# Masked latent attention followed by a top-two routed expert feed-forward

A Trainium2 kernel in raw Bass, and a series of changes to it. Each change is traced through the code, then its result is given.

The kernel runs 32 batches of latent cross-attention, software-pipelined over the engines, and then an expert feed-forward over NT = 63 tiles of 128 routed rows. Matrix operands are split into a high and a low FP16 part, and PE sums three of the four partial products in PSUM. In the feed-forward PE transposes a tile, ACT and DVE split it and apply the gated SiLU, PE may transpose an activation half through `aP`, and Pool adds the weighted result into `out` by indirect DMA. Expert weights are split ahead of their tiles; places 4 to 7 go through `wsp` in DRAM and are reloaded by SP into one of four slots. Ordering across engines is by explicit semaphores, whose counts are mostly computed from the tile, batch and half indices.

## The inputs

The reference program's inputs, by name, type and shape:

~~~text
x: float32 [32, 112, 256]
ctx_1024: float32 [32, 375, 256]
mask_BxS2_bk0: bool [32, 375]
g_xattn: float32 [1]
g_ffn: float32 [1]
L0_xattn_kv_gate: float32 []
L0_xattn_gamma_media: float32 [256]
L0_xattn_beta_media: float32 [256]
L0_xattn_gamma_lat: float32 [256]
L0_xattn_beta_lat: float32 [256]
L0_xattn_Wq: float32 [256, 512]
L0_xattn_Wk: float32 [256, 512]
L0_xattn_Wv: float32 [256, 512]
L0_xattn_Wout: float32 [512, 256]
L0_ffn_conf_w: float32 [8, 256]
L0_ffn_conf_b: float32 [8]
L0_ffn_gate_w: float32 [8, 1024, 256]
L0_ffn_up_w: float32 [8, 1024, 256]
L0_ffn_down_w: float32 [8, 256, 1024]
L0_ffn_wealth: float32 [8]
~~~

## The kernel

This version passes the check below. Parts that the changes do not touch are left out, as marked.

~~~python
from contextlib import ExitStack
import concourse.bass as bass
from concourse import mybir
F32 = mybir.dt.float32
F16 = mybir.dt.float16
BF16 = mybir.dt.bfloat16
I32 = mybir.dt.int32
U8 = mybir.dt.uint8
ALU = mybir.AluOpType
ACT = mybir.ActivationFunctionType
AX = mybir.AxisListType
P = 128
B, S, D = 32, 112, 256
SC = 375
CJ, CP = 3, 125
KD = D // P
H, DH = 8, 64
INNER = H * DH
MB = INNER // P
NK = SC + S + 1
QC = NK
TC = NK + S
KC = 4
KR = NK // KC
E, I = 8, 1024
IB = I // P
SCALE = DH ** -0.5
EPS = 1e-5
NEG = -1e30
PQ, PZ, PK, PV_, NPIECE = 0, 2, 4, 4 + MB, 4 + MB + KC
PRO = 2 + NPIECE
QB = MB // 2
SLOT_PIECES = {0: [PQ, PQ + 1], 2: [PK, PK + 1], 3: [PK + 2], 4: [PK + 3, PV_], 5: [PV_ + 1], 6: [PV_ + 2], 7: [PV_ + 3]}
SLOTS = 4
LN_MAX = D ** 0.5
TOP = 2.0 ** 14
P_TOP = 2.0 ** 12
TOK = B * S
PAIRS = B // 2
PADT = -(-(2 * S + P - 1) // P)
CAP = TOK + PADT * P - 2 * S
NT = (2 * TOK + E * (P - 1)) // P
XROWS = E * CAP + P
XW = D + 2
WCOL = 3 * KD * I
WG, WU, WD = 0, KD * I, 2 * KD * I
PIECES = 6
PCOL = WCOL // PIECES
AHEAD = 4
assert AHEAD * P * E <= 2 * (TOK - 8 * S)
RELOADS = 4
TURNED = (0, 1)
X_TOP = 2.0 ** 10
A_TOP = 2.0 ** -21
SPAN = 5
assert all(SPAN * p < -(-2 * (TOK - 8 * S) * p // (E * P)) for p in range(1, E))
ORDER = (0, 1, 2, 3, 4, 5, 6, 7)
QUADS = B // 4
RCHAIN = 20
QUAD_AT = {(1, 2): (1, 1, 0), (1, 4): (0, 1, 0), (1, 5): (0, 0, 2), (1, 6): (1, 0, 0), (1, 7): (1, 0, 0),
           (2, 2): (1, 1, 0), (2, 4): (0, 1, 0), (2, 5): (0, 0, 2), (2, 6): (1, 0, 0), (2, 7): (1, 0, 0),
           (3, 2): (1, 1, 0), (3, 4): (0, 1, 0), (3, 5): (0, 0, 2), (3, 6): (1, 0, 0)}
ECHAIN = 6
SPLIT_SQ = {(B - 1, h): (h,) for h in range(PIECES)}
SPLIT_AT = {(B - 1, 7): (0, 1), (B, 0): (2,), (B, 1): (3,), (B, 2): (4,), (B, 6): (5,)}
ORDER_AT = {2: (0, 1, 2), 4: (3, 4, 5), 5: (6, 7, 8), 6: (9, 10, 11)}
LAST_QUAD_AT = {(3, 2): (1, 1, 0), (3, 3): (2, 0, 0), (3, 4): (1, 1, 0)}
QUAD_STEPS = {1: 0, 2: 7, 3: 14}
PAIR_AT = {(B - 1, 5): (0, 1, 2, 3), (B - 1, 6): (4, 5, 6, 7, 8), (B - 1, 7): (9, 10, 11, 12, 13),
# ... lines 70 to 72 left out
def build(nc, x, ctxt, mask, scal, lnw, wqkv, wout, confw, confbw, wffn, out):
    xs = nc.dram_tensor("routed_rows", (XROWS, XW), F32).ap()
    wsp = nc.dram_tensor("split_experts", (E - SLOTS, P, 2, WCOL), F16).ap()
    ctx = ExitStack()
    with ctx:
        def sem(name):
            return ctx.enter_context(nc.semaphore(name))
        def sb(name, shape, dt, stack=ctx):
            return stack.enter_context(nc.sbuf_tensor(name, shape, dt))
        def psum(name, shape, stack):
            return stack.enter_context(nc.psum_tensor(name, shape, F32))
# ... lines 84 to 111 left out
        t_exp_i = sb("t_exp_i", [1, 64], I32)
        t_row_i = sb("t_row_i", [1, 64], I32)
        reg_off = sb("reg_off", [1, E], F32)
        padrows = sb("padrows", [P, XW], F32)
        first_f = sb("first_f", [1, AHEAD], F32)
        first_i = sb("first_i", [1, AHEAD], I32)
        xt = [sb(f"xt{i}", [P, XW], F32) for i in range(AHEAD)]
        x1 = [sb(f"x1_{i}", [S, D], F32) for i in range(2)]
        filled = sb("filled", [S, E], F32)
        first_pref = sb("first_pref", [S, E], F32)
        tok_id = sb("tok_id", [S, 4], F32)
        zrow = sb("zrow", [S, 4, 2, XW], F32)
        lg = sb("lg", [S, 4, E], F32)
# ... lines 125 to 230 left out
        uP = [psum(f"uP{i}", [P, 512], ppb) for i in range(2)]
        aP = psum("aP", [P, 512], ppb)
        ppb.close()
        pb.close()
        s_carry = sem("s_carry")
        s_wld = [sem(f"s_wld{i}") for i in range(4)]
        s_cld, s_const, s_ident, s_pad0 = sem("s_cld"), sem("s_const"), sem("s_ident"), sem("s_pad0")
        s_squares, s_lnkv, s_bound, s_small, s_sch, s_fit = sem("s_squares"), sem("s_lnkv"), sem("s_bound"), sem("s_small"), sem("s_sch"), sem("s_fit")
        s_wsplit, s_wready, s_gate, s_dconst = sem("s_wsplit"), sem("s_wready"), sem("s_gate"), sem("s_dconst")
        s_xc = [sem(f"s_xc{i}") for i in range(2)]
        s_mask = [sem(f"s_mask{i}") for i in range(2)]
        s_xres = [sem(f"s_xres{i}") for i in range(2)]
        s_x1st = [sem(f"s_x1st{i}") for i in range(2)]
# ... lines 244 to 254 left out
        s_scat = [sem(f"s_scat{i}") for i in range(2)]
        s_raw = [sem(f"s_raw{i}") for i in range(PIECES)]
        s_rawp = [sem(f"s_rawp{i}") for i in range(PIECES)]
        s_esq, s_bnd, s_ech, s_epow, s_esc = sem("s_esq"), sem("s_bnd"), sem("s_ech"), sem("s_epow"), sem("s_esc")
        s_whi, s_wlo, s_wput, s_there = sem("s_whi"), sem("s_wlo"), sem("s_wput"), sem("s_there")
        s_order, s_padr, s_tab, s_tabch, s_padw = [sem(n) for n in ("s_order", "s_padr", "s_tab", "s_tabch", "s_padw")]
        s_xt = [sem(f"s_xt{i}") for i in range(4)]
        s_xtp, s_xthi, s_xtlo, s_gu, s_silu, s_act = [sem(n) for n in (
            "s_xtp", "s_xthi", "s_xtlo", "s_gu", "s_silu", "s_act")]
        s_at, s_athi, s_atlo, s_down, s_yw, s_add = [sem(n) for n in (
            "s_at", "s_athi", "s_atlo", "s_down", "s_yw", "s_add")]
        def need(eng, semaphore, count):
            if not isinstance(count, int) or count > 0:
                eng.wait_ge(semaphore, count)
        def apart(eng):
            eng.sem_inc(s_carry, 1)
        def holds(b, lo, hi):
            return lo <= b <= hi if isinstance(b, int) else True
# ... lines 273 to 278 left out
        def turned(t, i):
            return t * len(TURNED) + TURNED.index(i) + 1
        def in_place(p):
            return min(p, SLOTS)
        def constant(place, c):
            if isinstance(place, int):
                return consts[:, place, c:c + 1]
            return consts[:, bass.ds(place, 1), c:c + 1].rearrange("p e c -> p (e c)")
        def piece_cols(c):
            return slice(c * PCOL, (c + 1) * PCOL)
        block = ctx.enter_context(nc.Block())
        @block.sync
        def _(sp):
            def load_rows(b, p):
                need(sp, s_z, b - 1)
                need(sp, s_max, H * (b - 4) + 2)
                apart(sp)
                bb = bass.ds(b, 1)
                sp.dma_start(xc[p][:, :, :], ctxt[bb, :, :].rearrange("a (p j) d -> (a p) j d", j=CJ)).then_inc(s_xc[p], 16)
                sp.dma_start(xl[p][:, :], x[bb, :, :].rearrange("a s d -> (a s) d")).then_inc(s_xc[p], 16)
            def load_mask(b, p):
                need(sp, s_madd, b - 1)
                apart(sp)
                sp.dma_start(mraw[p][:, :], mask[bass.ds(b, 1), :].to_broadcast([S, SC])).then_inc(s_mask[p], 16)
            def load_residual(b, p):
                need(sp, s_x1, b - 1)
                apart(sp)
                sp.dma_start(xres[p][:, :], x[bass.ds(b, 1), :, :].rearrange("a s d -> (a s) d")).then_inc(s_xres[p], 16)
            def store_x1(b, p):
                sp.wait_ge(s_x1, b + 1)
                apart(sp)
                sp.dma_start(out[bass.ds(b * S, S), :], x1[p][:, :]).then_inc(s_x1st[p], 16)
            def turn_of(b, p):
                if holds(b, 0, B - 1):
                    load_rows(b, p)
                if holds(b, 1, B):
                    load_mask(b - 1, 1 - p)
                if holds(b, 4, B + 3):
                    load_residual(b - 4, p)
                if holds(b, 5, B + 4):
                    store_x1(b - 5, 1 - p)
            def load_raw(p):
                e = sp.value_load(order_i[0:1, p:p + 1], min_val=0, max_val=E - 1)
                for c in range(PIECES):
                    need(sp, s_wlo, (p - 1) * PIECES + c + 1)
                    sp.dma_start(raw[:, piece_cols(c)],
                                 wffn[bass.ds(e, 1), :, piece_cols(c)].rearrange("a p c -> (a p) c")).then_inc(s_raw[c], 16)
            sp.sem_inc(s_there, 16 * RELOADS * SLOTS)
            for b in range(8):
                turn_of(b, b % 2)
            with sp.Fori(4, B // 2) as g:
                for k in range(2):
                    turn_of(g * 2 + k, k)
            for b in range(B, B + 2):
                turn_of(b, b % 2)
            sp.wait_ge(s_order, 1)
            sp.wait_ge(s_wready, 2)
            load_raw(0)
            for b in range(B + 2, B + 4):
                turn_of(b, b % 2)
            def load_place(n):
                step_ = WCOL // RELOADS
                for c in range(RELOADS):
                    sp.dma_start(W2[:, n % SLOTS, :, c * step_:(c + 1) * step_],
                                 wsp[n - SLOTS, :, :, c * step_:(c + 1) * step_]).then_inc(s_there, 16)
                sp.wait_ge(s_there, 16 * RELOADS * (n + 1))
            sp.wait_ge(s_padr, 1)
            for e in range(E):
                r = sp.value_load(pad_row_i[0:1, e:e + 1], min_val=0, max_val=E * CAP - PADT * P)
                sp.dma_start(xs[bass.ds(r, PADT * P), :].rearrange("(j p) w -> p j w", p=P),
                             padrows[:, :].unsqueeze(1).to_broadcast([P, PADT, XW])).then_inc(s_padw, 16)
            load_raw(1)
            turn_of(B + 4, 0)
            sp.wait_ge(s_tab, 1)
            for n in range(SLOTS, E):
                last = sp.value_load(tile_end_i[0:1, n - SLOTS:n - SLOTS + 1], min_val=0, max_val=NT)
                sp.wait_ge(s_wput, 16 * (n - SLOTS + 1))
                sp.wait_ge(s_down, last + 1)
                apart(sp)
                load_place(n)
# ... lines 359 to 361 left out
        def _(pool):
            nc.gpsimd.memset(ident[:, :], 0.0).then_inc(s_ident, 1)
            nc.gpsimd.memset(ones[:, :], 1.0).then_inc(s_ident, 1)
            nc.gpsimd.memset(minus_half[:, :], -0.5)
            for i in range(2):
# ... lines 367 to 370 left out
            for i in range(2):
                nc.gpsimd.memset(madd[i][:, SC:NK - 1], 0.0)
                nc.gpsimd.memset(madd[i][:, NK - 1:NK], NEG)
            nc.gpsimd.memset(padrows[:, :], 0.0).then_inc(s_ident, 1)
            nc.gpsimd.iota(iot[:, :], pattern=[[1, 64]], base=0, channel_multiplier=1)
            nc.gpsimd.iota(iot2[:, 0, :, :], pattern=[[1, E], [0, E]], base=0, channel_multiplier=0)
            nc.gpsimd.iota(iot2[:, 1, :, :], pattern=[[0, E], [1, E]], base=0, channel_multiplier=0).then_inc(s_ident, 1)
            pool.wait_ge(s_ident, 4)
            nc.gpsimd.affine_select(out=ident[:, :], in_=ident[:, :], compare_op=ALU.not_equal, fill=1.0,
                                    base=0, pattern=[[-1, P]], channel_multiplier=1)
            nc.gpsimd.affine_select(out=earlier[:, :], in_=ones[0:S, 0:S], compare_op=ALU.is_gt, fill=0.0,
                                    base=0, pattern=[[1, S]], channel_multiplier=-1).then_inc(s_const, 1)
            pool.wait_ge(s_dconst, 1)
            pool.dma_start(xs[E * CAP:E * CAP + P, :], padrows[:, :]).then_inc(s_pad0, 16)
            pool.dma_start(out[TOK:TOK + P, :], padrows[:, 0:D]).then_inc(s_pad0, 16)
            def rstd(b):
                chain = [0]
                def link(ins):
                    chain[0] += 1
                    ins.then_inc(s_rch, 1)
                    pool.wait_ge(s_rch, b * 7 + chain[0])
                    apart(pool)
                pool.wait_ge(s_mv, b + 1)
                need(pool, s_z, b)
                apart(pool)
                link(nc.gpsimd.tensor_scalar(rs_t[:, :], mv[:, :, 1], EPS, None, ALU.add))
                link(nc.gpsimd.tensor_tensor(rs[:, :], rs_t[:, :], minus_half[:, 0:4], ALU.pow))
                lat = rs[:, 3:4]
                link(nc.gpsimd.tensor_tensor(rs_t[:, 0:1], mv[:, 3, 1:2], lat, ALU.mult))
                link(nc.gpsimd.tensor_scalar(rs_t[:, 1:2], rs_t[:, 0:1], lat, EPS, ALU.mult, ALU.add))
                link(nc.gpsimd.tensor_tensor(rs_t[:, 2:3], rs_t[:, 1:2], minus_half[:, 0:1], ALU.pow))
                link(nc.gpsimd.tensor_tensor(lat, lat, rs_t[:, 2:3], ALU.mult))
                link(nc.gpsimd.tensor_tensor(shift[:, :], mv[:, :, 0], rs[:, :], ALU.mult))
                nc.gpsimd.tensor_scalar(shift[:, :], shift[:, :], -1.0, None, ALU.mult).then_inc(s_rstd, 1)
            def rows_lo(b, p):
                pool.wait_ge(s_zhi, b + 1)
                apart(pool)
                nc.gpsimd.tensor_tensor(zTs[p][:, 1, :, :], zT[:, :, :], zTs[p][:, 0, :, :], ALU.subtract).then_inc(s_zsplit, 1)
            def mask_bias(b, p):
                pool.wait_ge(s_mask[p], load_count(b, p, 16))
# ... lines 411 to 422 left out
            def expert_pow(p):
                pool.wait_ge(s_ech, p * ECHAIN + 2)
                apart(pool)
                nc.gpsimd.tensor_tensor(epow[:, :], ebound[:, :], minus_half[:, 0:3], ALU.pow).then_inc(s_epow, 1)
            def load_raw(p, some):
                e = pool.value_load(order_i[0:1, p:p + 1], min_val=0, max_val=E - 1)
                for c in some:
                    pool.wait_ge(s_wlo, (p - 1) * PIECES + c + 1)
                    apart(pool)
                    pool.dma_start(raw[:, piece_cols(c)],
                                   wffn[bass.ds(e, 1), :, piece_cols(c)].rearrange("a p c -> (a p) c")).then_inc(s_rawp[c], 16)
# ... lines 434 to 451 left out
            def load_count(b, p, step):
                return (b // 2 + 1) * step if isinstance(b, int) else (b - p) * (step // 2) + step
            def load_tile(t, k):
                early = isinstance(t, int) and t < AHEAD
                row = pool.value_load(first_i[0:1, t:t + 1] if early else t_row_i[0:1, t:t + 1] if isinstance(t, int) else t_row_i[0:1, bass.ds(t, 1)],
                                      min_val=0, max_val=E * CAP)
                pool.dma_start(xt[k][:, :], xs[bass.ds(row, P), :]).then_inc(s_xt[k], 16)
            def body(b, g, q):
                p = g % 2
                quad = g == 3 and holds(b, 7, B - 1)
                if holds(b, 0, B - 2):
                    mask_bias(b + 1, 1 - p)
                if holds(b, 0, B - 3):
                    rows_lo(b + 2, p)
                if holds(b, 0, B - 4):
                    rstd(b + 3)
                if b == B - 1:
                    scatter(q - 1, 0)
                if b == B:
                    scatter(QUADS - 2, 1)
                    pool.wait_ge(s_order, 1)
                    pool.wait_ge(s_scat[0], 64 * (QUADS - 2))
                    pool.wait_ge(s_scat[1], 64 * (QUADS - 2))
                    for t in range(AHEAD):
                        load_tile(t, t)
                if holds(b, 1, B):
                    rstd1(b - 1)
                if b == B - 1:
                    expert_pow(0)
                if b == B:
                    scatter_pair(QUADS - 1, 0)
                if isinstance(b, int) and b == B + 1:
                    scatter_pair(QUADS, 1)
                if quad and b < B - 1:
                    scatter(q - 1, 0)
                if g == 0 and holds(b, 8, B - 1):
                    scatter(q - 2, 1)
            rstd(0)
            pool.wait_ge(s_sch, 3)
            nc.gpsimd.tensor_tensor(small[:, :], bound[:, :], minus_half[:, 0:5], ALU.pow).then_inc(s_small, 1)
            rstd(1)
            mask_bias(0, 0)
            rows_lo(0, 0)
            rstd(2)
            rows_lo(1, 1)
            for b in range(B + 2):
                body(b, b % 4, b // 4)
            def add_tile(t, k):
                pool.wait_ge(s_yw, t + 1)
                apart(pool)
                pool.indirect_dma_start(out[:, :], bass.IndirectOffsetOnAxis(ap=xt[k][:, D:D + 1].bitcast(I32), axis=0),
                                        ysb[k % 2][:, :], None, compute_op=ALU.add).then_inc(s_add, 16)
            def step(t, k):
                if holds(t, 2, NT):
                    pool.wait_ge(s_add, t * 16 - 16)
                    apart(pool)
                if holds(t, AHEAD - 2, NT - 3):
                    load_tile(t + 2, (k + 2) % 4)
                p = t // SPAN + 1
                if p < E and t % SPAN == 3:
                    expert_pow(p)
                if holds(t, 1, NT):
                    add_tile(t - 1, (k - 1) % 4)
                if p < E - 1 and t % SPAN == 4:
                    load_raw(p + 1, range(0, 3))
                if 2 <= p < E and t % SPAN == 0:
                    load_raw(p, range(3, PIECES))
            pool.wait_ge(s_tab, 1)
            pool.wait_ge(s_scat[0], 64 * QUADS)
            pool.wait_ge(s_scat[1], 64 * QUADS)
            pool.wait_ge(s_pad0, 32)
            pool.wait_ge(s_x1st[0], 16 * PAIRS)
            pool.wait_ge(s_x1st[1], 16 * PAIRS)
            for t in range(3):
                step(t, t % 4)
            for t in range(3, NT + 1):
                step(t, t % 4)
            pool.wait_ge(s_add, 16 * NT)
        @block.scalar
        def _(act):
            act.dma_start(scal_sb[:, :], scal[0:1, :].to_broadcast([P, 3])).then_inc(s_cld, 16)
            act.dma_start(lnv[:, :, :], lnw[:, :, :]).then_inc(s_cld, 16)
            act.dma_start(confT[:, :, :], confw[:, :, :]).then_inc(s_cld, 16)
            act.dma_start(confb[:, :, :].rearrange("p a e -> p (a e)"), confbw[0:1, :].to_broadcast([S, 2 * E])).then_inc(s_cld, 16)
            for i in range(3):
                act.dma_start(wr[:, i, :], wqkv[i, :, :]).then_inc(s_wld[i], 16)
            act.dma_start(wr[:, 3, :], wout[:, :]).then_inc(s_wld[3], 16)
            act.wait_ge(s_cld, 64)
            nc.scalar.activation(gates[:, :], scal_sb[:, 0:2], ACT.Tanh).then_inc(s_gate, 1)
            act.wait_ge(s_lnkv, 1)
            nc.scalar.activation(lnsq[:, 0:2, :], lnv[:, 0:4:2, :], ACT.Square, scale=LN_MAX, accum_out=sq[:, 4:5])
            nc.scalar.activation(lnsq[:, 2:4, :], lnv[:, 1:4:2, :], ACT.Square, accum_out=sq[:, 5:6])
            nc.scalar.activation(lnsq[:, 4, :], lnkv[:, 0, :], ACT.Square, scale=LN_MAX, accum_out=sq[:, 6:7])
            nc.scalar.activation(lnsq[:, 5, :], lnkv[:, 1, :], ACT.Square, accum_out=sq[:, 7:8])
            for i in range(4):
                act.wait_ge(s_wld[i], 16)
                last = nc.scalar.activation(wsq[:, i, :], wr[:, i, :], ACT.Square, accum_out=sq[:, i:i + 1])
            last.then_inc(s_squares, 1)
            def weights_hi(i):
                act.wait_ge(s_fit, 1)
                nc.scalar.activation(ws[:, 0, i, :], wr[:, i, :], ACT.Copy, scale=fit[:, i:i + 1]).then_inc(s_wsplit, 1)
            def norm_rows(b, p, part):
                if part == 0:
                    act.wait_ge(s_rstd, b + 1)
                    need(act, s_piece, 0 if isinstance(b, int) and b == 0 else zseq(b - 1, KD - 1) + 1)
                    for i in range(2):
                        nc.scalar.activation(z[0:CP, i, :], xc[p][:, i, :], ACT.Identity, bias=shift[0:CP, i:i + 1], scale=rs[0:CP, i:i + 1])
                else:
                    nc.scalar.activation(z[0:CP, 2, :], xc[p][:, 2, :], ACT.Identity, bias=shift[0:CP, 2:3], scale=rs[0:CP, 2:3])
                    nc.scalar.activation(z[0:S, 3, :], xl[p][:, :], ACT.Identity, bias=shift[0:S, 3:4], scale=rs[0:S, 3:4]).then_inc(s_z, 1)
            def rows_out(b):
                need(act, s_zsplit, b)
                if isinstance(b, int) and b == 0:
                    act.wait_ge(s_fit, 2)
                for k in range(KD):
                    act.wait_ge(s_piece, zseq(b, k) + 1)
                    nc.scalar.activation(zT[:, k, 0:SC], fP[k][:, 0:SC], ACT.Identity,
                                         bias=lnv[:, 1, k:k + 1], scale=lnv[:, 0, k:k + 1]).then_inc(s_phi, 1)
            def rows_hi(b, p):
                act.wait_ge(s_plo, zseq(b, KD - 1) + 1)
                nc.scalar.activation(zTs[p][:, 0, :, :], zT[:, :, :], ACT.Copy).then_inc(s_zhi, 1)
            def piece_hi(b, p, n):
                act.wait_ge(s_piece, seq(b - 1, n) + 1)
# ... lines 575 to 582 left out
            def exps(b, p, h):
                n = b * H + h
                act.wait_ge(s_max, n + 1)
                need(act, s_pt, n - 1)
                nc.scalar.activation(pr[h % 2][:, :], ms[h % 2][:, :], ACT.Exp, bias=nmax[p][:, h:h + 1], scale=-1.0,
# ... lines 588 to 669 left out
            def expert_hi(p, c):
                if c == 0:
# ... lines 672 to 674 left out
                    if p > SLOTS:
                        act.wait_ge(s_wput, 16 * (p - SLOTS))
                nc.scalar.activation(W2[:, in_place(p), 0, piece_cols(c)], raw[:, piece_cols(c)], ACT.Copy,
                                     scale=escale[:, c // 2:c // 2 + 1]).then_inc(s_whi, 1)
            def put_place(p):
                act.wait_ge(s_wlo, (p + 1) * PIECES)
                act.dma_start(wsp[p - SLOTS, :, :, :], W2[:, SLOTS, :, :]).then_inc(s_wput, 16)
            for part in range(2):
                norm_rows(0, 0, part)
            weights_hi(0)
            rows_out(0)
            weights_hi(1)
            rows_hi(0, 0)
            for i in range(2, 4):
                weights_hi(i)
            for part in range(2):
                norm_rows(1, 1, part)
            for n in range(NPIECE):
                if n == PZ:
                    rows_out(1)
                    rows_hi(1, 1)
                elif n != PZ + 1:
                    piece_hi(0, 0, n)
# ... lines 698 to 701 left out
            def place_of(t):
                return 0 if t < 3 else act.value_load(t_exp_i[0:1, t:t + 1], min_val=0, max_val=E - 1)
            def tile_hi(t, q):
                act.wait_ge(s_xtp, t + 1)
                nc.scalar.activation(xT[q][:, 0, :, :], xP, ACT.Copy, scale=X_TOP).then_inc(s_xthi, 1)
            def silu(t, i, place):
                act.wait_ge(s_gu, t * 2 + (i + 1))
                need(act, s_act, (t - 1) * 2 + (i + 1))
                nc.scalar.activation(sg[i][:, :], gP[i][:, :], ACT.Silu, scale=constant(place, 0)).then_inc(s_silu, 1)
            def act_hi(t, q, i):
                if i in TURNED:
                    act.wait_ge(s_at, turned(t, i))
                else:
                    act.wait_ge(s_act, t * 2 + (i + 1))
                need(act, s_down, t)
                src = aP if i in TURNED else act_h[i]
                nc.scalar.activation(aT[q][i][:, 0, :, :].rearrange("p m s -> p (m s)"), src[:, :], ACT.Copy).then_inc(s_athi, 1)
            def step(t, k):
                q = k % 2
                if t < NT:
                    if t == 3:
                        act.wait_ge(s_tab, 1)
                    place = place_of(t)
                    silu(t, 0, place)
                if t > 0:
                    act_hi(t - 1, 1 - q, 1)
                if t < NT - 1:
                    tile_hi(t + 1, 1 - q)
                if t < NT:
                    if 0 not in TURNED:
                        act_hi(t, q, 0)
                    silu(t, 1, place)
                    if 0 in TURNED:
                        act_hi(t, q, 0)
                p, j = t // SPAN + 1, t % SPAN
                if p < E:
                    if j < 3:
                        for c in (2 * j, 2 * j + 1):
                            expert_squares(p, c)
                    else:
                        for c in range((j - 3) * 3, (j - 2) * 3):
                            expert_hi(p, c)
                if SLOTS < p <= E and j == 0:
                    put_place(p - 1)
# ... lines 746 to 749 left out
        def _(dve):
            dve.wait_ge(s_ident, 4)
            nc.vector.tensor_copy(turn[:, :], iot[0:1, :])
            nc.vector.tensor_tensor(before[:, :, :], iot2[:, 1, :, :], iot2[:, 0, :, :], ALU.is_le)
            nc.vector.tensor_scalar(reg_off[:, :], iot[0:1, 0:E], float(CAP), None, ALU.mult)
            for g in range(4):
                nc.vector.tensor_scalar(tok_id[:, g:g + 1], iot[0:S, 0:1], float(g * S), None, ALU.add)
            nc.vector.tensor_scalar(padrows[:, D:D + 1].bitcast(I32), iot[:, 0:1], float(TOK), None, ALU.add).then_inc(s_dconst, 1)
            for e in range(E):
                nc.vector.memset(filled[:, e:e + 1], float(e * CAP))
# ... lines 760 to 844 left out
            def link(ins):
                chain[0] += 1
                ins.then_inc(s_route, 1)
# ... lines 848 to 952 left out
            def tlink(ins):
                tchain[0] += 1
                ins.then_inc(s_tabch, 1)
                dve.wait_ge(s_tabch, tchain[0])
# ... lines 957 to 959 left out
            def expert_bound(p, sums):
                dve.wait_ge(s_bnd, p + 1)
                elink(p, 1, nc.vector.tensor_reduce(ebound[:, :], sums[:, 0:PIECES].rearrange("p (m c) -> p m c", c=2), AX.X, ALU.add))
                elink(p, 2, nc.vector.tensor_scalar(ebound[:, :], ebound[:, :], 1e-18, None, ALU.max))
# ... lines 964 to 1039 left out
                    if holds(b, 0, B - 4):
                        if h == 3:
                            norm_stats(b + 3, 1 - p)
            def logits(b, g):
                dve.wait_ge(s_logit, b + 1)
                nc.vector.tensor_tensor(lg[:, g, :], lg_P, confb[:, 0, :], ALU.add).then_inc(s_lg, 1)
            dve.wait_ge(s_cld, 64)
            nc.vector.tensor_scalar(lnkv[:, :, :], lnv[:, 2:4, :], scal_sb[:, 2:3], None, ALU.mult).then_inc(s_lnkv, 1)
            norm_stats(0, 0)
            dve.wait_ge(s_mv, 1)
            norm_stats(1, 1)
            def slink(n, ins):
                ins.then_inc(s_sch, 1)
                dve.wait_ge(s_sch, n)
            def weights_lo(i):
                dve.wait_ge(s_wsplit, i + 1)
                return nc.vector.scalar_tensor_tensor(out=ws[:, 1, i, :], in0=wr[:, i, :], scalar=fit[:, i:i + 1], in1=ws[:, 0, i, :],
                                                      op0=ALU.mult, op1=ALU.subtract)
# ... lines 1058 to 1065 left out
            nc.vector.tensor_scalar(lnkv[:, :, :], lnkv[:, :, :], fit[:, 4:5], None, ALU.mult)
            nc.vector.tensor_scalar(lnv[:, :, :], lnv[:, :, :], fit[:, 4:5], None, ALU.mult).then_inc(s_fit, 1)
            slink(5, nc.vector.tensor_scalar(held[:, :], fit[:, 0:3], small[:, 4:5], None, ALU.mult))
            nc.vector.tensor_tensor(twice[:, 0:1], held[:, 0:1], held[:, 1:2], ALU.mult)
            slink(6, nc.vector.tensor_tensor(twice[:, 1:2], held[:, 2:3], fit[:, 3:4], ALU.mult))
            slink(7, nc.vector.reciprocal(undo[:, :], twice[:, :]))
            nc.vector.tensor_scalar(sim_undo[:, :], undo[:, 0:1], -SCALE, None, ALU.mult)
            dve.wait_ge(s_gate, 1)
            nc.vector.tensor_scalar(gates[:, 0:1], gates[:, 0:1], undo[:, 1:2], None, ALU.mult).then_inc(s_fit, 1)
            weights_lo(0)
            dve.wait_ge(s_fit, 3)
            latents_out(0)
            weights_lo(1).then_inc(s_wready, 1)
            weights_lo(2)
            weights_lo(3).then_inc(s_wready, 1)
            norm_stats(2, 0)
            dve.wait_ge(s_const, 1)
            nc.vector.tensor_copy(earlier_h[:, :], earlier[:, :])
            nc.vector.memset(ones_h[:, :], 1.0)
# ... lines 1085 to 1091 left out
            def place_of(t):
                return 0 if t < 3 else dve.value_load(t_exp_i[0:1, t:t + 1], min_val=0, max_val=E - 1)
            def tile_lo(t, q):
                dve.wait_ge(s_xthi, t + 1)
                nc.vector.scalar_tensor_tensor(out=xT[q][:, 1, :, :], in0=xP, scalar=X_TOP, in1=xT[q][:, 0, :, :],
                                               op0=ALU.mult, op1=ALU.subtract).then_inc(s_xtlo, 1)
            def gated(t, i, place):
                dve.wait_ge(s_silu, t * 2 + (i + 1))
                if i in TURNED:
                    need(dve, s_at, turned(t - 1, i))
                else:
                    need(dve, s_atlo, (t - 1) * 2 + (i + 1))
                nc.vector.scalar_tensor_tensor(out=act_h[i][:, :], in0=uP[i][:, :], scalar=constant(place, 2), in1=sg[i][:, :],
                                               op0=ALU.mult, op1=ALU.mult).then_inc(s_act, 1)
            def act_lo(t, q, i):
                dve.wait_ge(s_athi, t * 2 + (i + 1))
                src = aP if i in TURNED else act_h[i]
                nc.vector.tensor_tensor(aT[q][i][:, 1, :, :].rearrange("p m s -> p (m s)"), src[:, :],
                                        aT[q][i][:, 0, :, :].rearrange("p m s -> p (m s)"), ALU.subtract).then_inc(s_atlo, 1)
            def weigh(t, k, place):
                dve.wait_ge(s_down, t + 2)
                need(dve, s_add, (t - 1) * 16)
                nc.vector.tensor_scalar(ysb[k % 2][:, :], yP, xt[k][:, D + 1:D + 2], constant(place, 1), ALU.mult, ALU.mult).then_inc(s_yw, 1)
            def step(t, k, place, last_place):
                q = k % 2
                p, j = t // SPAN + 1, t % SPAN
                if t < NT:
                    gated(t, 0, place)
                if t > 0:
                    act_lo(t - 1, 1 - q, 1)
                if t < NT - 1:
                    tile_lo(t + 1, 1 - q)
                if t < NT and 0 not in TURNED:
                    act_lo(t, q, 0)
                if p < E and j == 3:
                    expert_bound(p, bP)
                if t < NT:
                    gated(t, 1, place)
                    if 0 in TURNED:
                        act_lo(t, q, 0)
                if p < E and j == 3:
                    expert_scale(p)
                if t > 0:
                    weigh(t - 1, (k - 1) % 4, last_place)
                if p < E and j >= 3:
                    for c in range((j - 3) * 3, (j - 2) * 3):
                        expert_lo(p, c)
            def tile_table():
                count_rows()
                tlink(nc.vector.tensor_tensor(placed[:, :, :], at_place[:, :, :], over(counts[0:1, :]), ALU.mult))
                tlink(nc.vector.tensor_reduce(cnt_p[:, :], placed[:, :, :], AX.X, ALU.add))
                tlink(nc.vector.tensor_scalar(nt_i[:, :], cnt_p[:, :], float(P - 1), None, ALU.add))
                tlink(nc.vector.tensor_scalar(nt_i[:, :], nt_i[:, :], P.bit_length() - 1, None, ALU.arith_shift_right))
                tlink(nc.vector.tensor_copy(nt_f[:, :], nt_i[:, :]))
                tlink(nc.vector.tensor_tensor(nt_cum[:, :, :], before[:, :, :], over(nt_f[:, :]), ALU.mult))
                tlink(nc.vector.tensor_reduce(tile_end[:, :], nt_cum[:, :, :], AX.X, ALU.add))
                tlink(nc.vector.tensor_copy(tile_end_i[:, :], tile_end[:, :]))
                tlink(nc.vector.tensor_tensor(past[:, :, :], turn[:, :].unsqueeze(2).to_broadcast([1, 64, E]),
                                              tile_end[:, :].unsqueeze(1).to_broadcast([1, 64, E]), ALU.is_ge))
                tlink(nc.vector.tensor_reduce(t_exp[:, :], past[:, :, :], AX.X, ALU.add))
                tlink(nc.vector.tensor_scalar(t_exp_i[:, :], t_exp[:, :], float(E - 1), None, ALU.min))
                tlink(nc.vector.tensor_tensor(jump[:, :], region[:, 1:E + 1], region[:, 0:E], ALU.subtract))
                tlink(nc.vector.scalar_tensor_tensor(out=jump[:, :], in0=nt_f[:, :], scalar=-float(P), in1=jump[:, :], op0=ALU.mult, op1=ALU.add))
                tlink(nc.vector.tensor_tensor(past_jump[:, :, :], past[:, :, :], jump[:, :].unsqueeze(1).to_broadcast([1, 64, E]), ALU.mult))
                tlink(nc.vector.tensor_reduce(t_row[:, :], past_jump[:, :, :], AX.X, ALU.add))
                tlink(nc.vector.scalar_tensor_tensor(out=t_row[:, :], in0=turn[:, :], scalar=float(P), in1=t_row[:, :], op0=ALU.mult, op1=ALU.add))
                tlink(nc.vector.tensor_scalar(t_row[:, :], t_row[:, :], region[:, 0:1], None, ALU.add))
                nc.vector.tensor_scalar(t_row_i[:, :], t_row[:, :], float(E * CAP), None, ALU.min).then_inc(s_tab, 1)
            tile_lo(0, 0)
            place = None
            for t in range(NT + 1):
                last_place, place = place, None if t == NT else place_of(t)
                step(t, t % 4, place, last_place)
                if t == 0:
                    tile_table()
        @block.tensor
        def _(pe):
            PARTS = [(0, 0), (0, 1), (1, 0)]
            def product(o, lhs, rhs, blocks):
                todo = [(k, a, c) for k in range(blocks) for a, c in PARTS]
                for n, (k, a, c) in enumerate(todo):
# ... lines 1173 to 1186 left out
            def piece(b, p, n):
                if n == PQ:
                    pe.wait_ge(s_zsplit, b + 1)
                bank_free(seq(b - 1, n))
                o = fP[n % 2]
# ... lines 1192 to 1205 left out
            def sims(b, p, h):
                n = b * H + h
                pe.wait_ge(s_plo, seq(b - 1, PK + h // 2) + 1)
                need(pe, s_max, n)
                for t, (a, c) in enumerate(PARTS):
# ... lines 1211 to 1265 left out
            def body(b, g, q):
                p = g % 2
                for h in range(H):
                    if h % 2 == 0 and holds(b, 0, B - 1):
                        sims(b, p, h)
                    if h == 4 and holds(b, 1, B):
                        heads_T(b - 1)
                    if h == 1 and holds(b, 0, B - 3):
                        rows_T(b + 2)
                    if holds(b, 0, B - 2):
                        for n in SLOT_PIECES.get(h, []):
                            piece(b + 1, 1 - p, n)
                    if h == 5 and holds(b, 1, B):
                        out_proj(b - 1)
                    if h == 7 and holds(b, 1, B):
                        norm2_T(b - 1, (g - 1) % 4)
                    if h == 1 and g == 3 and holds(b, 5, B - 1):
                        ranks(q - 1, 0, 4, (b - 1) * H + 6)
                    if h < 2 and holds(b, 1, B):
                        probs_T(b - 1, H - 2 + h)
                    if isinstance(b, int) and (b, h) == (B, 3):
                        ranks(QUADS - 1, 0, 2, B * H)
                    if isinstance(b, int) and (b, h) == (B + 1, 5):
                        ranks(QUADS, 2, 4, B * H)
                    if h == 3 and g == 3 and holds(b, 5, B - 1):
                        pe.wait_ge(s_route, (q - 1) * RCHAIN + 16)
                    if h >= 2 and holds(b, 0, B - 1):
                        probs_T(b, h - 2)
                    if h < 3 and holds(b, 1, B):
                        values(b - 1, 1 - p, H - 3 + h)
                    if h >= 3 and holds(b, 0, B - 1):
                        values(b, p, h - 3)
                    if h == 0 and holds(b, 2, B + 1):
                        confidences(b - 2)
                    if isinstance(b, int) and (b, h) == (B - 1, 6):
                        expert_sums(0, fP[0])
            pe.wait_ge(s_const, 1)
            pe.wait_ge(s_squares, 1)
            nc.tensor.matmul(simP[0][:, 0:8], ones[:, :], sq[:, :], start=True, stop=True).then_inc(s_bound, 1)
            rows_T(0)
            pe.wait_ge(s_wready, 1)
            for n in range(NPIECE):
                if n == PZ:
                    rows_T(1)
                elif n != PZ + 1:
                    if n == PV_:
                        pe.wait_ge(s_wready, 2)
                    piece(0, 0, n)
            for b in range(B + 2):
                body(b, b % 4, b // 4)
            def tile_T(t, k):
                pe.wait_ge(s_xt[k], t // 4 * 16 + 16 if isinstance(t, int) else (t - k) * 4 + 16)
                need(pe, s_xtlo, t)
                for i in range(KD):
                    last = nc.tensor.transpose(xP[:, i, :], xt[k][:, i * P:(i + 1) * P], ident[:, :])
                last.then_inc(s_xtp, 1)
            W2_bytes = W2[:, :, :, :].rearrange("p s h c -> p (s h c)").bitcast(U8)
            def weights_of(byte, a, off, n):
                return W2_bytes[:, bass.ds(byte + (a * WCOL + off) * 2, n * 2)].bitcast(F16)
            def byte_of(place):
                return place % SLOTS * (2 * WCOL * 2)
            def gate_up(t, q, i, slot_):
# ... lines 1328 to 1347 left out
            def down(t, q, slot_):
                pe.wait_ge(s_atlo, t * 2 + 2)
                need(pe, s_yw, t)
                product(yP, lambda k, a: aT[q][k // 4][:, a, k % 4, :],
                        lambda k, a: weights_of(slot_, a, WD + k * D, D), IB).then_inc(s_down, 1)
            def place_of(t):
                return 0 if t < 3 else pe.value_load(t_exp_i[0:1, t:t + 1], min_val=0, max_val=E - 1)
            def weights_there(place):
                pe.wait_ge(s_wlo, place * PIECES + PIECES)
                pe.wait_ge(s_there, place * (16 * RELOADS) + 16 * RELOADS)
            def step(t, k, byte, last_byte):
                q = k % 2
                if t < NT:
                    gate_up(t, q, 0, byte)
                if t > 0:
                    act_T(t - 1, 1)
                if t < NT - 1:
                    tile_T(t + 1, (k + 1) % 4)
                if t // SPAN + 1 < E and t % SPAN == 3:
                    expert_sums(t // SPAN + 1, bP)
                if t < NT:
                    gate_up(t, q, 1, byte)
                place = next_byte = None
                if t == 2:
                    pe.wait_ge(s_tab, 1)
                if t < NT - 1:
                    place = place_of(t + 1)
                    next_byte = byte_of(place)
                if t < NT and 0 in TURNED:
                    act_T(t, 0)
                if t > 0:
                    down(t - 1, 1 - q, last_byte)
                if t < NT - 1:
                    weights_there(place)
                return next_byte
# ... lines 1383 to 1389 left out
def kernel(**inputs):
# ... lines 1391 to 1413 left out
    aps = {k: nc.dram_tensor(k, w.shape, mybir.dt.from_np(w.dtype), kind="ExternalInput").ap() for k, w in data.items()}
    out = nc.dram_tensor("out", (TOK + P, D), F32, kind="ExternalOutput").ap()
# ... lines 1416 to 1419 left out
~~~

## The check

Each version is built for the chip and then run in the instruction-level simulator with its race detector on. The run must end, and the outputs must be finite and agree with the reference within bounds. A version can fail by a data race (a PSUM bank conflict among them), a semaphore race, a deadlock, NaN or inf, wrong values, a read of memory that it has not written, or a refusal by the build. The simulator fills memory that was never written with NaN and refuses most reads of bytes that still belong to an earlier tile.

## Change 1, to the kernel above

~~~diff
--- before.py
+++ after.py
@@ -323,7 +323,6 @@
                     need(sp, s_wlo, (p - 1) * PIECES + c + 1)
                     sp.dma_start(raw[:, piece_cols(c)],
                                  wffn[bass.ds(e, 1), :, piece_cols(c)].rearrange("a p c -> (a p) c")).then_inc(s_raw[c], 16)
-            sp.sem_inc(s_there, 16 * RELOADS * SLOTS)
             for b in range(8):
                 turn_of(b, b % 2)
             with sp.Fori(4, B // 2) as g:
@@ -349,6 +348,7 @@
                              padrows[:, :].unsqueeze(1).to_broadcast([P, PADT, XW])).then_inc(s_padw, 16)
             load_raw(1)
             turn_of(B + 4, 0)
+            sp.sem_inc(s_there, 16 * RELOADS * SLOTS)
             sp.wait_ge(s_tab, 1)
             for n in range(SLOTS, E):
                 last = sp.value_load(tile_end_i[0:1, n - SLOTS:n - SLOTS + 1], min_val=0, max_val=NT)
@@ -723,13 +723,13 @@
                         act.wait_ge(s_tab, 1)
                     place = place_of(t)
                     silu(t, 0, place)
+                    if 0 not in TURNED:
+                        act_hi(t, q, 0)
                 if t > 0:
                     act_hi(t - 1, 1 - q, 1)
                 if t < NT - 1:
                     tile_hi(t + 1, 1 - q)
                 if t < NT:
-                    if 0 not in TURNED:
-                        act_hi(t, q, 0)
                     silu(t, 1, place)
                     if 0 in TURNED:
                         act_hi(t, q, 0)
@@ -1099,8 +1099,6 @@
                 dve.wait_ge(s_silu, t * 2 + (i + 1))
                 if i in TURNED:
                     need(dve, s_at, turned(t - 1, i))
-                else:
-                    need(dve, s_atlo, (t - 1) * 2 + (i + 1))
                 nc.vector.scalar_tensor_tensor(out=act_h[i][:, :], in0=uP[i][:, :], scalar=constant(place, 2), in1=sg[i][:, :],
                                                op0=ALU.mult, op1=ALU.mult).then_inc(s_act, 1)
             def act_lo(t, q, i):
@@ -1117,12 +1115,12 @@
                 p, j = t // SPAN + 1, t % SPAN
                 if t < NT:
                     gated(t, 0, place)
+                    if 0 not in TURNED:
+                        act_lo(t, q, 0)
                 if t > 0:
                     act_lo(t - 1, 1 - q, 1)
                 if t < NT - 1:
                     tile_lo(t + 1, 1 - q)
-                if t < NT and 0 not in TURNED:
-                    act_lo(t, q, 0)
                 if p < E and j == 3:
                     expert_bound(p, bP)
                 if t < NT:
~~~

The change moves SP's `s_there` increment later, moves the calls guarded by `0 not in TURNED` up in the ACT and DVE steps, and drops `gated`'s `s_atlo` wait. Two things are to be checked: whether SP reaches the `s_there` increment without waiting on work that needs it, and whether the calls and waits executed under `TURNED = (0, 1)` keep `act_h[0]` and `aT` ordered.

`weights_there` on PE and `load_place` on SP are the printed waits on `s_there`. `load_place(4)` follows the moved increment on SP and awaits 320, which is 256 plus its own 64. Before the increment SP awaits batch-phase counts: `s_z`, `s_max`, `s_madd`, `s_x1` up to 32, `s_order`, `s_wready`, `s_padr`, and `s_wlo` up to 6 in `load_raw(1)`. PE reaches `weights_there` only after `for b in range(B + 2):`, with batch 31's `out_proj` issued, and there awaits `s_wlo` at 6 before `s_there`. SP therefore arrives without any feed-forward tile.

`TURNED` is still `(0, 1)`, so every `if 0 not in TURNED` body is skipped and `gated` always takes its `s_at` branch. `gated(t, 0, place)` awaits `s_at` at 2t - 1, so `act_T(t - 1, 0)` has read `act_h[0]`. ACT runs `act_hi(t - 1, 1 - q, 1)` and then `act_hi(t, q, 0)`, counts 2t and 2t + 1; DVE's `act_lo` calls follow the same order. `down(t)` awaits `s_atlo` at 2t + 2, which is half 1 of tile t. `weigh(t)` takes tile t at `s_down` t + 2, so `act_hi`'s count t means `down(t - 2)` has read `aT[q]`.

Verdict: it passes the check.

Result: the version passed the check.

## Change 2, on top of change 1

~~~diff
--- before.py
+++ after.py
@@ -49,7 +49,7 @@
 AHEAD = 4
 assert AHEAD * P * E <= 2 * (TOK - 8 * S)
 RELOADS = 4
-TURNED = (0, 1)
+TURNED = (1,)
 X_TOP = 2.0 ** 10
 A_TOP = 2.0 ** -21
 SPAN = 5
~~~

The change sets `TURNED` to `(1,)`, so half 0 goes from `act_h[0]` straight to `act_hi` and `act_lo`, at the places where the guarded calls now stand. Two things are to be checked: whether `s_atlo` at `t * 2 + 2` implies that both halves of tile `t` are written before `down` reads `aT`, and whether each `s_athi` count that `act_lo` awaits implies the matching `act_hi`.

With `TURNED = (1,)` the DVE step runs `gated(t, 0, place)`, `act_lo(t, q, 0)` and only then `act_lo(t - 1, 1 - q, 1)`. The increments of `s_atlo` therefore come as half 0 of tile 0, half 0 of tile 1, half 1 of tile 0: counts 1, 2, 3. `down(0)` awaits `t * 2 + 2`, that is 2, which `act_lo(1, 1, 0)` supplies. The low part of `aT[0][1]` is written by `act_lo(0, 0, 1)`, the third call. PE's `product` in `down(0)` reads both parts of `aT[0][1]` after a wait that stops one DVE instruction short of that write.

`act_hi` has the same order on ACT: half 0 of tile t is count 2t for t from 1 and half 1 of tile t - 1 is 2t + 1. `act_lo(t, q, 0)` awaits 2t + 1, which covers both, and `act_lo(t - 1, 1 - q, 1)` follows it on DVE, so the high parts are complete. This place holds.

What stays open is the low part of half 1: PE's read of `aT[0][1][:, 1]` is unordered against DVE's write, a data race that can hand `down` stale bytes.

Verdict: it fails with a data race.

Result: the version failed with a data race.

~~~text
RaceCondition: Single-core race (core 0)
READ(aT01) without proper synchronization with prior op WRITE(aT01) which is DVE instruction #2077, but this READ is only synchronized with DVE instructions through #2076.
Prior Instruction I-12825 : DVE TensorTensor wait:S[s_athi]>=2 out=[dt.float16@aT01_set+512:[[1024, 128], [1, 512]]] in=[dt.float32@aP_set:[[512, 128], [1, 512]], dt.float16@aT01_set:[[1024, 128], [1, 512]]] op=AluOpType.subtract  update:S[s_atlo]++1
Current Instruction I-25704 :  PE Matmult out=[dt.float32@yP_set:[[512, 128], [1, 256]]] in=[dt.float16@W2_set+5120:[[61440, 128], [1, 256]], dt.float16@aT01_set+512:[[1024, 128], [1, 128]]] start_tensor_calc=False stop_tensor_calc=False tile_size=(128, 128) tile_position=(0, 0) 
~~~

## Change 3, to the kernel above

~~~diff
--- before.py
+++ after.py
@@ -291,7 +291,6 @@
         def _(sp):
             def load_rows(b, p):
                 need(sp, s_z, b - 1)
-                need(sp, s_max, H * (b - 4) + 2)
                 apart(sp)
                 bb = bass.ds(b, 1)
                 sp.dma_start(xc[p][:, :, :], ctxt[bb, :, :].rearrange("a (p j) d -> (a p) j d", j=CJ)).then_inc(s_xc[p], 16)
@@ -323,7 +322,6 @@
                     need(sp, s_wlo, (p - 1) * PIECES + c + 1)
                     sp.dma_start(raw[:, piece_cols(c)],
                                  wffn[bass.ds(e, 1), :, piece_cols(c)].rearrange("a p c -> (a p) c")).then_inc(s_raw[c], 16)
-            sp.sem_inc(s_there, 16 * RELOADS * SLOTS)
             for b in range(8):
                 turn_of(b, b % 2)
             with sp.Fori(4, B // 2) as g:
@@ -349,6 +347,7 @@
                              padrows[:, :].unsqueeze(1).to_broadcast([P, PADT, XW])).then_inc(s_padw, 16)
             load_raw(1)
             turn_of(B + 4, 0)
+            sp.sem_inc(s_there, 16 * RELOADS * SLOTS)
             sp.wait_ge(s_tab, 1)
             for n in range(SLOTS, E):
                 last = sp.value_load(tile_end_i[0:1, n - SLOTS:n - SLOTS + 1], min_val=0, max_val=NT)
~~~

The change removes the `s_max` wait from SP's `load_rows` and moves SP's `s_there` increment to after `turn_of(B + 4, 0)`. Two things are to be checked: whether `s_z` at `b - 1` orders every reader of the old `xc[p]` and `xl[p]` before the new loads, and whether SP reaches the `s_there` increment without waiting on work that needs it.

`load_rows(b, p)` refills the buffers of batch b - 2. `norm_rows` on ACT reads `xc[p]` and `xl[p]`, and its last activation raises `s_z`, so count b - 1 is the end of `norm_rows(b - 2)`; the Trainium skill's PSUM page calls ScalarE's queue strict FIFO. The statistics come earlier: `rstd(b - 2)` awaits `s_mv` at b - 1, and `norm_rows(b - 2)` awaits `s_rstd` at b - 1. The dropped count `H * (b - 4) + 2` names a head of batch b - 4. For b = 2 and 3 it was -14 and -6, so `need` emitted nothing and those refills rested on `s_z` alone. The readers are ordered.

The waits on SP before the moved increment are `s_z`, `s_madd`, `s_x1` up to 32, `s_order`, `s_wready`, `s_padr`, and `s_wlo` up to 6 in `load_raw(1)`. PE awaits `s_there` in `weights_there`, after its whole `for b in range(B + 2):` loop and after its own wait for `s_wlo` at 6. SP's `load_place(4)` awaits 256 + 64 and stands behind the increment. None of the counts SP needs belongs to a feed-forward tile.

Verdict: it passes the check.

Result: the version passed the check.

## Change 4, on top of change 1

~~~diff
--- before.py
+++ after.py
@@ -49,7 +49,7 @@
 AHEAD = 4
 assert AHEAD * P * E <= 2 * (TOK - 8 * S)
 RELOADS = 4
-TURNED = (0, 1)
+TURNED = (1,)
 X_TOP = 2.0 ** 10
 A_TOP = 2.0 ** -21
 SPAN = 5
@@ -1099,6 +1099,8 @@
                 dve.wait_ge(s_silu, t * 2 + (i + 1))
                 if i in TURNED:
                     need(dve, s_at, turned(t - 1, i))
+                else:
+                    need(dve, s_atlo, (t - 1) * 2 + (i + 1))
                 nc.vector.scalar_tensor_tensor(out=act_h[i][:, :], in0=uP[i][:, :], scalar=constant(place, 2), in1=sg[i][:, :],
                                                op0=ALU.mult, op1=ALU.mult).then_inc(s_act, 1)
             def act_lo(t, q, i):
~~~

The change sets `TURNED` to `(1,)` and restores in `gated` the `s_atlo` wait for a half that is not turned. Two things are to be checked: whether `s_atlo` at `t * 2 + 2` implies that both halves of tile `t` are written before `down` reads `aT`, and whether `gated`'s wait on `s_atlo` can always be met by `act_lo` calls that DVE has already issued.

On DVE each step now runs `act_lo(t, q, 0)` straight after `gated(t, 0, place)`, ahead of `act_lo(t - 1, 1 - q, 1)`. Step 0 gives `s_atlo` 1 for half 0 of tile 0. Step 1 gives 2 for half 0 of tile 1, then 3 for half 1 of tile 0. PE's `down(0)` awaits `t * 2 + 2`, which is 2, so the wait ends with `act_lo(1, 1, 0)`. The write of the low part of `aT[0][1]` by `act_lo(0, 0, 1)` is the increment after that. `down` then reads `aT[0][1][:, 1]` in one of the three terms of `PARTS`. The count does not imply both halves.

`gated(t, 0, place)` awaits `s_atlo` at 2t - 1. Steps 0 to t - 1 have issued 1 + 2(t - 1) = 2t - 1 `act_lo` calls before it: 1 for t = 1, 3 for t = 2. The wait is met by calls already on DVE's queue, so nothing deadlocks there.

That restored wait holds back DVE, not PE. PE's matmul read and DVE's write of the same bytes of `aT[0][1]` remain unordered: a data race.

Verdict: it fails with a data race.

Result: the version failed with a data race.

~~~text
RaceCondition: Single-core race (core 0)
READ(aT01) without proper synchronization with prior op WRITE(aT01) which is DVE instruction #2077, but this READ is only synchronized with DVE instructions through #2076.
Prior Instruction I-12826 : DVE TensorTensor wait:S[s_athi]>=2 out=[dt.float16@aT01_set+512:[[1024, 128], [1, 512]]] in=[dt.float32@aP_set:[[512, 128], [1, 512]], dt.float16@aT01_set:[[1024, 128], [1, 512]]] op=AluOpType.subtract  update:S[s_atlo]++1
Current Instruction I-25766 :  PE Matmult out=[dt.float32@yP_set:[[512, 128], [1, 256]]] in=[dt.float16@W2_set+5120:[[61440, 128], [1, 256]], dt.float16@aT01_set+512:[[1024, 128], [1, 128]]] start_tensor_calc=False stop_tensor_calc=False tile_size=(128, 128) tile_position=(0, 0) 
~~~

## Change 5, to the kernel above

~~~diff
--- before.py
+++ after.py
@@ -47,9 +47,10 @@
 PIECES = 6
 PCOL = WCOL // PIECES
 AHEAD = 4
+XT_BUFS = 6
 assert AHEAD * P * E <= 2 * (TOK - 8 * S)
 RELOADS = 4
-TURNED = (0, 1)
+TURNED = (1,)
 X_TOP = 2.0 ** 10
 A_TOP = 2.0 ** -21
 SPAN = 5
@@ -115,7 +116,7 @@
         padrows = sb("padrows", [P, XW], F32)
         first_f = sb("first_f", [1, AHEAD], F32)
         first_i = sb("first_i", [1, AHEAD], I32)
-        xt = [sb(f"xt{i}", [P, XW], F32) for i in range(AHEAD)]
+        xt = [sb(f"xt{i}", [P, XW], F32) for i in range(XT_BUFS)]
         x1 = [sb(f"x1_{i}", [S, D], F32) for i in range(2)]
         filled = sb("filled", [S, E], F32)
         first_pref = sb("first_pref", [S, E], F32)
@@ -258,7 +259,7 @@
         s_esq, s_bnd, s_ech, s_epow, s_esc = sem("s_esq"), sem("s_bnd"), sem("s_ech"), sem("s_epow"), sem("s_esc")
         s_whi, s_wlo, s_wput, s_there = sem("s_whi"), sem("s_wlo"), sem("s_wput"), sem("s_there")
         s_order, s_padr, s_tab, s_tabch, s_padw = [sem(n) for n in ("s_order", "s_padr", "s_tab", "s_tabch", "s_padw")]
-        s_xt = [sem(f"s_xt{i}") for i in range(4)]
+        s_xt = [sem(f"s_xt{i}") for i in range(XT_BUFS)]
         s_xtp, s_xthi, s_xtlo, s_gu, s_silu, s_act = [sem(n) for n in (
             "s_xtp", "s_xthi", "s_xtlo", "s_gu", "s_silu", "s_act")]
         s_at, s_athi, s_atlo, s_down, s_yw, s_add = [sem(n) for n in (
@@ -500,18 +501,21 @@
                 pool.wait_ge(s_yw, t + 1)
                 apart(pool)
                 pool.indirect_dma_start(out[:, :], bass.IndirectOffsetOnAxis(ap=xt[k][:, D:D + 1].bitcast(I32), axis=0),
-                                        ysb[k % 2][:, :], None, compute_op=ALU.add).then_inc(s_add, 16)
+                                        ysb[t % 2][:, :], None, compute_op=ALU.add).then_inc(s_add, 16)
             def step(t, k):
                 if holds(t, 2, NT):
                     pool.wait_ge(s_add, t * 16 - 16)
                     apart(pool)
-                if holds(t, AHEAD - 2, NT - 3):
-                    load_tile(t + 2, (k + 2) % 4)
+                if t == 0:
+                    for n in range(AHEAD, XT_BUFS):
+                        load_tile(n, n)
+                if 2 <= t < NT - 4:
+                    load_tile(t + 4, (t + 4) % XT_BUFS)
                 p = t // SPAN + 1
                 if p < E and t % SPAN == 3:
                     expert_pow(p)
                 if holds(t, 1, NT):
-                    add_tile(t - 1, (k - 1) % 4)
+                    add_tile(t - 1, (t - 1) % XT_BUFS)
                 if p < E - 1 and t % SPAN == 4:
                     load_raw(p + 1, range(0, 3))
                 if 2 <= p < E and t % SPAN == 0:
@@ -1111,7 +1115,7 @@
             def weigh(t, k, place):
                 dve.wait_ge(s_down, t + 2)
                 need(dve, s_add, (t - 1) * 16)
-                nc.vector.tensor_scalar(ysb[k % 2][:, :], yP, xt[k][:, D + 1:D + 2], constant(place, 1), ALU.mult, ALU.mult).then_inc(s_yw, 1)
+                nc.vector.tensor_scalar(ysb[t % 2][:, :], yP, xt[t % XT_BUFS][:, D + 1:D + 2], constant(place, 1), ALU.mult, ALU.mult).then_inc(s_yw, 1)
             def step(t, k, place, last_place):
                 q = k % 2
                 p, j = t // SPAN + 1, t % SPAN
@@ -1158,12 +1162,11 @@
                 tlink(nc.vector.tensor_scalar(t_row[:, :], t_row[:, :], region[:, 0:1], None, ALU.add))
                 nc.vector.tensor_scalar(t_row_i[:, :], t_row[:, :], float(E * CAP), None, ALU.min).then_inc(s_tab, 1)
             tile_lo(0, 0)
+            tile_table()
             place = None
             for t in range(NT + 1):
                 last_place, place = place, None if t == NT else place_of(t)
                 step(t, t % 4, place, last_place)
-                if t == 0:
-                    tile_table()
         @block.tensor
         def _(pe):
             PARTS = [(0, 0), (0, 1), (1, 0)]
@@ -1314,7 +1317,7 @@
             for b in range(B + 2):
                 body(b, b % 4, b // 4)
             def tile_T(t, k):
-                pe.wait_ge(s_xt[k], t // 4 * 16 + 16 if isinstance(t, int) else (t - k) * 4 + 16)
+                pe.wait_ge(s_xt[k], t // XT_BUFS * 16 + 16)
                 need(pe, s_xtlo, t)
                 for i in range(KD):
                     last = nc.tensor.transpose(xP[:, i, :], xt[k][:, i * P:(i + 1) * P], ident[:, :])
@@ -1362,7 +1365,7 @@
                 if t > 0:
                     act_T(t - 1, 1)
                 if t < NT - 1:
-                    tile_T(t + 1, (k + 1) % 4)
+                    tile_T(t + 1, (t + 1) % XT_BUFS)
                 if t // SPAN + 1 < E and t % SPAN == 3:
                     expert_sums(t // SPAN + 1, bP)
                 if t < NT:
~~~

The change takes half 0 out of `TURNED`, deepens `xt` and `s_xt` from four to six, loads tiles four steps ahead, and runs `tile_table` before DVE's first step. Two things are to be checked: whether every reader of an `xt` buffer, the indirect add included, has finished before `load_tile(t + 4, ...)` refills it, and whether `tile_table` has its inputs at its new place without waiting on later work.

`load_tile(t + 4, ...)` in Pool's step t refills slot (t + 4) % 6, which held tile t - 2. The step first awaits `s_add` at 16(t - 1), the full count of all t - 1 adds issued so far, so the indirect add of tile t - 2 has landed. That add awaited `s_yw` at t - 1, so `weigh(t - 2)` has read its column; `weigh` awaited `down(t - 2)`, behind `tile_T(t - 2)` on PE. Tiles 4 and 5 enter unused slots in step 0, and steps 2 to NT - 5 load tiles 6 to NT - 1. `tile_T` awaits n // 6 * 16 + 16 on its slot, matching the loads. All readers are done.

`tile_table` moves ahead of DVE's step 0 only. That step writes `act_h`, `xT` and `aT`, none of which the table reads, and `place_of` reads no table for t < 3. `tile_lo(0, 0)` still stands before the table and awaits `s_xthi`, behind PE's first `tile_T`, which PE issues after its whole batch loop, so PE's routing work precedes the table. Each `tlink` awaits `s_tabch`, which DVE itself raises, so the links need no later tile.

For `TURNED = (1,)`, ACT and DVE both handle half 1 of tile t - 1 before half 0 of tile t. `s_athi` and `s_atlo` count 2t and 2t + 1, as `act_lo` and `down` await.

Verdict: it passes the check.

Result: the version passed the check.
